# Cross-attention with residual, then top-2 routed mixture-of-experts feed-forward

A Trainium2 kernel in raw Bass, and a series of changes to it. Each change is traced through the code, then its result is given.

A setup phase transposes the weights, projects keys and values, and splits the side term. A loop over blocks of 512 rows then runs layer norm, the query projection, attention in 16 units, the residual, a second norm, gating and top-2 routing, and Pool scatters each normalised row twice into per-expert lists in DRAM. The same loop stages the expert weights and splits them into two fp16 parts. A second loop takes list tiles of 256 rows through the expert's two matrix products and adds the scaled results to `out` by indirect DMA. Each engine runs its own program, ordered across engines by counted semaphores and within an engine by `Chain`, which attaches an increment to an instruction and waits for it.

## The inputs

The reference program's inputs, by name, type and shape:

~~~text
x: float32 [2, 1024, 256]
ctx_1024: float32 [2, 77, 256]
condB_tau: float32 [2]
fside_BxS2_0: float32 [2, 77]
L0_xcond_Wq: float32 [256, 256]
L0_xcond_bq: float32 [256]
L0_xcond_Wk: float32 [256, 256]
L0_xcond_bk: float32 [256]
L0_xcond_Wv: float32 [256, 256]
L0_xcond_bv: float32 [256]
L0_xcond_Wo: float32 [256, 256]
L0_xcond_bo: float32 [256]
L0_ffn_gate_w: float32 [256, 8]
L0_ffn_fc_w: float32 [8, 256, 1024]
L0_ffn_proj_w: float32 [8, 1024, 256]
~~~

## The kernel

This version passes the check below.

~~~python
from contextlib import ExitStack
import concourse.bass as bass
from concourse import mybir
F32 = mybir.dt.float32
F16 = mybir.dt.float16
BF16 = mybir.dt.bfloat16
I32 = mybir.dt.int32
U32 = mybir.dt.uint32
ALU = mybir.AluOpType
ACT = mybir.ActivationFunctionType
AX = mybir.AxisListType
P = 128
LN_EPS = 1e-5
W_SCALE = 64.0
H = 16
LIST_TILE = 256
LIST_PAD = LIST_TILE
class Chain:
    def __init__(self, eng, sem, base=0):
        self.eng, self.sem, self.base, self.n = eng, sem, base, 0
    def __call__(self, ins):
        self.n += 1
        ins.then_inc(self.sem, 1)
        self.eng.wait_ge(self.sem, self.base + self.n)
def settle(eng, passed):
    eng.sem_inc(passed, 1)
def build(nc, x, ctx_in, tau, fside, Wq, bq, Wk, bk, Wv, bv, Wo, bo, gate_w, fc_w, proj_w, out):
    B, S, D = x.shape
    KV = ctx_in.shape[1]
    E, _, F = fc_w.shape
    DK = D // H
    N = B * S
    T = 4
    BLK = T * P
    NBLK = N // BLK
    HALVES = S // BLK
    KD = D // P
    NG = H // 4
    U = NG * T
    CAP = N + LIST_PAD
    NT = (2 * N + E * (LIST_TILE - 1)) // LIST_TILE
    DUMMY = E * CAP
    ROW = D + 2
    SUB = LIST_TILE // P
    NP = F // (2 * P)
    WE = 2 * KD * F
    MAXT = N // LIST_TILE
    CH = 512
    assert (KD, DK, SUB, F // P, NBLK) == (2, 16, 2, 8, B * HALVES) and 2 * E * 4 * CH == NBLK * U * CH
    assert E * KD * F * 2 == NBLK * U * CH
    lists = nc.dram_tensor("lists", (E * CAP + LIST_TILE, ROW), F32, kind="Internal").ap()
    with ExitStack() as es:
        def sb(name, shape, dt=F32):
            return es.enter_context(nc.sbuf_tensor(name, shape, dt))
        def sem(name):
            return es.enter_context(nc.semaphore(name))
        ps = es.enter_context(nc.psum_tensor("ps", [P, 8, 512], F32))
        SCORE, PROBT, OUTB, SUMB, ODD = [0, 1, 2, 3], [4, 5], 6, 7, [2, 3]
        HID, YB, XB = [0, 1, 2, 3], [4, 5], [6, 7]
        ident = sb("ident", [P, P])
        tri = sb("tri", [P, P], BF16)
        ones_bf = sb("ones_bf", [P, P], BF16)
        head_mask = sb("head_mask", [P, 2, 4])
        iota_e = sb("iota_e", [P, E])
        pad_rows = sb("pad_rows", [P, SUB, ROW])
        fcw = sb("fcw", [P, E * WE], F16)
        prw = sb("prw", [P, E * WE], F16)
        gate = sb("gate", [P, KD, E])
        wqT = sb("wqT", [P, KD, D])
        woT = sb("woT", [P, KD, D])
        bq_sb = sb("bq_sb", [P, KD])
        bk_sb = sb("bk_sb", [P, KD])
        bo_sb = sb("bo_sb", [P, D])
        tau4 = sb("tau4", [P, B])
        w_stage = sb("w_stage", [P, 2, CH])
        kT = sb("kT", [P, KD, B, KV])
        v = sb("v", [KV, B, D])
        kbd = sb("kbd", [P, KD, 2, 4, KV])
        vpad = sb("vpad", [KV, H, 2 * DK])
        ones_pad = sb("ones_pad", [KV, 2, 2 * DK])
        dparts = sb("dparts", [3, B, KV], BF16)
        dcur = sb("dcur", [3, 4, KV], BF16)
        tau_cur = sb("tau_cur", [P, 1])
        x_in = sb("x_in", [P, T, D])
        x1 = sb("x1", [P, T, D])
        xnT = sb("xnT", [P, KD, BLK])
        qT = sb("qT", [P, KD, BLK])
        attnT = sb("attnT", [P, KD, BLK])
        probs = sb("probs", [P, 3, 4, KV])
        nmax = sb("nmax", [P, 2, 4])
        arena = sb("arena", [P, 4096])
        rows = sb("rows", [P, T, 2, ROW])
        stats = sb("stats", [P, T, 6])
        mv = sb("mv", [P, T, 2])
        ln = sb("ln", [P, 6, T])
        top8 = sb("top8", [P, T, 8])
        top8_at = sb("top8_at", [P, T, 8], U32)
        which = sb("which", [P, 2, T])
        chosen = sb("chosen", [P, 2, T, E])
        chosen_bf = sb("chosen_bf", [P, T, E], BF16)
        place_t = sb("place_t", [P, T, E])
        place = sb("place", [P, E])
        list_base = sb("list_base", [1, E])
        pos = sb("pos", [P, 2, T], I32)
        tw = sb("tw", [P, 4, T])
        row_no = sb("row_no", [P, T])
        tab_j = sb("tab_j", [1, E, MAXT])
        tab_jw = sb("tab_jw", [1, E, MAXT])
        tab_t = sb("tab_t", [1, NT, E])
        tab_w = sb("tab_w", [1, 3, NT, E])
        tab_s = sb("tab_s", [1, 6, E])
        tab_r = sb("tab_r", [1, 2, NT])
        tile_row = sb("tile_row", [1, NT], I32)
        tile_w = sb("tile_w", [1, NT], I32)
        pad_at = sb("pad_at", [1, E], I32)
        w_nat = arena[:, 0:2048].rearrange("p (w m d) -> p w m d", w=4, m=KD)
        wkvT = arena[:, 2048:3072].rearrange("p (w k d) -> p w k d", w=2, k=KD)
        ctx_nat = arena[0:KV, 3072:3584].rearrange("p (b d) -> p b d", b=B)
        ctxT = arena[:, 3584:3584 + KD * B * KV].rearrange("p (k n) -> p k n", k=KD)
        bv_sb = attnT[0:KV, 0, 0:D]
        d_row = attnT[0:1, 1, 0:B * KV]
        d_rest = qT[0:1, :, 0:B * KV]
        d_bf = qT[0:1, 0, 256:512].bitcast(BF16)
        d_bf3 = xnT[0:1, 0, 0:256].bitcast(BF16)[:, 0:3 * B * KV]
        probsT = arena[0:KV, :].rearrange("p (s j n) -> p s j n", s=2, j=4)
        h16 = arena[:, 0:2048].bitcast(F16).rearrange("p (s c n) -> p s c n", s=4, c=2)
        h32 = arena[:, 2048:3072].rearrange("p (s n) -> p s n", s=2)
        xT16 = arena[:, 3072:4096].bitcast(F16).rearrange("p (s c n) -> p s c n", s=2, c=2)
        x_list = rows[:, 0:2, :, :]
        y = x_in[:, :, :].rearrange("p (s h) d -> p s h d", s=2)
        y_row = sb("y_row", [P, 2, SUB], I32)
        y_scale = sb("y_scale", [P, 2, SUB])
        ctx_loaded, w_loaded, b_loaded, f_loaded = sem("ctx_loaded"), sem("w_loaded"), sem("b_loaded"), sem("f_loaded")
        x_loaded = sem("x_loaded")
        stage_loaded = [sem("stage_loaded0"), sem("stage_loaded1")]
        out_stored = sem("out_stored")
        consts_ready = sem("consts_ready")
        setup_pe, setup_act, setup_dve = sem("setup_pe"), sem("setup_act"), sem("setup_dve")
        d_split, d_moved = sem("d_split"), sem("d_moved")
        batch_ready, x_bias_added = sem("batch_ready"), sem("x_bias_added")
        pool_chain, dve_setup, dve_chain, act_chain, dve_tab = (
            sem("pool_chain"), sem("dve_setup"), sem("dve_chain"), sem("act_chain"), sem("dve_tab"))
        hid_high, pool_passed, dve_passed = sem("hid_high"), sem("pool_passed"), sem("dve_passed")
        var_ready, rstd_ready, xn_ready = sem("var_ready"), sem("rstd_ready"), sem("xn_ready")
        xT_made, xT_act, xT_dve, q_made, q_ready = sem("xT_made"), sem("xT_act"), sem("xT_dve"), sem("q_made"), sem("q_ready")
        scores_made, shifted, probs_ready = sem("scores_made"), sem("shifted"), sem("probs_ready")
        pT_made, pT_copied, pv_made, attn_ready = sem("pT_made"), sem("pT_copied"), sem("pv_made"), sem("attn_ready")
        o_made, x1_ready = sem("o_made"), sem("x1_ready")
        rows_ready, rows_copied, logits_made = sem("rows_ready"), sem("rows_copied"), sem("logits_made")
        gap_ready, exp_ready, chosen_ready, ranks_made = sem("gap_ready"), sem("exp_ready"), sem("chosen_ready"), sem("ranks_made")
        pos_ready, scattered, rows_free = sem("pos_ready"), sem("scattered"), sem("rows_free")
        w_high, w_rest = sem("w_high"), sem("w_rest")
        tables_ready, pads_written = sem("tables_ready"), sem("pads_written")
        list_loaded = [sem("list_loaded0"), sem("list_loaded1")]
        lx_made, lx_high, lx_rest = sem("lx_made"), sem("lx_high"), sem("lx_rest")
        hid_made, gelu_ready, hid_split, y_made, y_ready = (
            sem("hid_made"), sem("gelu_ready"), sem("hid_split"), sem("y_made"), sem("y_ready"))
        y_added, taken, adds_before = sem("y_added"), sem("taken"), sem("adds_before")
        def units():
            return [(m, par, t, (2 * m + par) * T + t) for m in range(KD) for par in range(2) for t in range(T)]
        def stage_dram(e, g, t):
            if g % 2 == 0:
                k, half = divmod(t, 2)
                return fc_w[bass.ds(e, 1), k * P:(k + 1) * P, half * CH:(half + 1) * CH].rearrange("e p n -> p (e n)")
            return proj_w[bass.ds(e, 1), 2 * t * P:(2 * t + 2) * P, :].rearrange("e (h p) n -> p (e h) n", p=P)
        def stage_sb(u, g):
            s = w_stage[:, u % 2, :]
            return s if g % 2 == 0 else s.rearrange("p (h n) -> p h n", h=2)
        def split_dst(e, g, t, part):
            if g % 2 == 0:
                k, half = divmod(t, 2)
                return fcw[:, bass.ds(e * WE + (2 * k + part) * F + half * CH, CH)]
            w = prw[:, :].rearrange("p (f c n) -> p f c n", c=2, n=D)
            return w[:, bass.ds(e * (F // P) + 2 * t, 2), part, :]
        block = es.enter_context(nc.Block())
        @block.sync
        def _(sp):
            for i, w in enumerate((Wk, Wv, Wq, Wo)):
                sp.dma_start(w_nat[:, i], w.rearrange("(m p) d -> p m d", p=P)).then_inc(w_loaded, 16)
            sp.dma_start(ctx_nat, ctx_in.rearrange("b k d -> k b d")).then_inc(ctx_loaded, 16)
            sp.dma_start(d_row, fside.rearrange("(a b) k -> a (b k)", a=1)).then_inc(f_loaded, 16)
            sp.dma_start(bk_sb[:], bk.rearrange("(m p) -> p m", p=P), allow_slow_non_contiguous=True).then_inc(b_loaded, 16)
            sp.dma_start(bq_sb[:], bq.rearrange("(m p) -> p m", p=P), allow_slow_non_contiguous=True).then_inc(b_loaded, 16)
            sp.dma_start(bv_sb, bv.rearrange("(a d) -> a d", a=1).to_broadcast([KV, D])).then_inc(b_loaded, 16)
            sp.dma_start(bo_sb[:], bo.rearrange("(a d) -> a d", a=1).to_broadcast([P, D])).then_inc(b_loaded, 16)
            sp.dma_start(tau4[:], tau.rearrange("(a b) -> a b", a=1).to_broadcast([P, B])).then_inc(b_loaded, 16)
            sp.dma_start(gate[:], gate_w.rearrange("(k p) e -> p k e", p=P)).then_inc(b_loaded, 16)
            sp.wait_ge(consts_ready, 1)
            sp.dma_start(out[N:N + LIST_PAD, :].rearrange("(h p) d -> p h d", p=P), pad_rows[:, :, 0:D]).then_inc(out_stored, 16)
            sp.dma_start(lists[DUMMY:DUMMY + LIST_TILE, :].rearrange("(h p) r -> p h r", p=P), pad_rows[:]).then_inc(pads_written, 16)
            x_rows = x.rearrange("b s d -> (b s) d")
            with sp.Fori(0, NBLK) as k:
                sp.wait_ge(x1_ready, k + 1)
                sp.dma_start(x_in[:], x_rows[bass.ds(k * BLK, BLK), :].rearrange("(t p) d -> p t d", p=P)).then_inc(x_loaded, 16)
                for m, par, t, u in units():
                    g = 2 * m + par
                    sp.wait_ge(w_rest, U * k + u + 1)
                    sp.dma_start(stage_sb(u, g), stage_dram(2 * k + g // 2, g, t)).then_inc(stage_loaded[u % 2], 16)
                sp.wait_ge(x1_ready, k + 2)
                sp.dma_start(out[bass.ds(k * BLK, BLK), :].rearrange("(t p) d -> p t d", p=P), x1[:]).then_inc(out_stored, 16)
            sp.wait_ge(tables_ready, 1)
            for e in range(E):
                at = sp.value_load(pad_at[0:1, e:e + 1], min_val=e * CAP, max_val=e * CAP + N)
                sp.dma_start(lists[bass.ds(at, LIST_PAD), :].rearrange("(h p) r -> p h r", p=P), pad_rows[:]).then_inc(pads_written, 16)
            sp.wait_ge(pads_written, 16 * (E + 1))
            sp.wait_ge(scattered, 16 * 2 * T * NBLK)
            def load_tile(t, slot):
                at = sp.value_load(tile_row[0:1, bass.ds(t, 1)], min_val=0, max_val=DUMMY)
                sp.dma_start(x_list[:, slot], lists[bass.ds(at, LIST_TILE), :].rearrange("(h p) r -> p h r", p=P)).then_inc(list_loaded[slot], 16)
            load_tile(0, 0)
            load_tile(1, 1)
            with sp.Fori(0, (NT - 2) // 2) as i:
                for s in range(2):
                    sp.wait_ge(lx_made, 2 * i + s + 1)
                    sp.wait_ge(taken, 2 * i + s + 1)
                    load_tile(2 * i + s + 2, s)
            for t in range(2 + (NT - 2) // 2 * 2, NT):
                sp.wait_ge(lx_made, t - 1)
                sp.wait_ge(taken, t - 1)
                load_tile(t, t % 2)
            sp.wait_ge(out_stored, 16 * (NBLK + 1))
            sp.wait_ge(y_added, 16 * SUB * NT)
        @block.gpsimd
        def _(pool):
            link = Chain(pool, pool_chain)
            link(pool.memset(pad_rows[:], 0.0))
            link(pool.iota(pad_rows[:, :, D + 1:D + 2].bitcast(I32), pattern=[[P, SUB], [0, 1]], base=N, channel_multiplier=1))
            link(pool.memset(ident[:], 0.0))
            link(pool.affine_select(out=ident[:], in_=ident[:], compare_op=ALU.not_equal, fill=1.0, base=0,
                                    pattern=[[-1, P]], channel_multiplier=1))
            pool.sem_inc(consts_ready, 1)
            link(pool.memset(ones_bf[:], 1.0))
            link(pool.memset(tri[:], 1.0))
            link(pool.affine_select(out=tri[:], in_=tri[:], compare_op=ALU.is_gt, fill=0.0, base=0,
                                    pattern=[[1, P]], channel_multiplier=-1))
            link(pool.memset(head_mask[:], 1.0))
            link(pool.affine_select(out=head_mask[:], in_=head_mask[:], compare_op=ALU.is_ge, fill=0.0, base=0,
                                    pattern=[[-DK, 2], [-2 * DK, 4]], channel_multiplier=1))
            link(pool.affine_select(out=head_mask[:], in_=head_mask[:], compare_op=ALU.is_ge, fill=0.0, base=DK - 1,
                                    pattern=[[DK, 2], [2 * DK, 4]], channel_multiplier=-1))
            for dst, base_step in ((iota_e, 1), (place, CAP), (list_base, CAP)):
                link(pool.iota(dst[:], pattern=[[base_step, E]], base=0, channel_multiplier=0, allow_small_or_imprecise_dtypes=True))
            link(pool.iota(row_no[:], pattern=[[P, T]], base=0, channel_multiplier=1, allow_small_or_imprecise_dtypes=True))
            link(pool.iota(tab_j[:], pattern=[[0, E], [LIST_TILE, MAXT]], base=0, channel_multiplier=0, allow_small_or_imprecise_dtypes=True))
            link(pool.iota(tab_t[:], pattern=[[1, NT], [0, E]], base=0, channel_multiplier=0, allow_small_or_imprecise_dtypes=True))
            link(pool.memset(ones_pad[:], 0.0))
            link(pool.memset(vpad[:], 0.0))
            for par in range(2):
                link(pool.memset(ones_pad[:, par, par * DK:(par + 1) * DK], 1.0))
            pool.sem_inc(consts_ready, 1)
            pool.sem_inc(rows_free, 1)
            with pool.Fori(0, B) as b:
                pool.wait_ge(attn_ready, 2 * KD * b + 2 * KD)
                pool.wait_ge(setup_act, 7)
                pool.wait_ge(setup_dve, 2)
                for m in range(KD):
                    pool.tensor_tensor(kbd[:, m].rearrange("p a j k -> p (a j) k"),
                                       kT[:, m, bass.ds(b, 1), :].to_broadcast([P, 8, KV]),
                                       head_mask[:].rearrange("p a (j o) -> p (a j) o", o=1).to_broadcast([P, 8, KV]), ALU.mult)
                for par in range(2):
                    pool.tensor_copy(vpad[:, par::2, par * DK:(par + 1) * DK],
                                     v[:, bass.ds(b, 1), :].rearrange("p b (h d) -> p (b h) d", h=H)[:, par::2, :])
                pool.wait_ge(d_moved, 48)
                pool.tensor_copy(dcur[:], dparts[:, bass.ds(b, 1), :].to_broadcast([3, 4, KV])).then_inc(batch_ready, 1)
                with pool.Fori(0, HALVES) as half:
                    k = b * HALVES + half
                    pool.wait_ge(xn_ready, k + 1)
                    pool.tensor_tensor(x_in[:], x_in[:], bo_sb[:].rearrange("p (o d) -> p o d", o=1).to_broadcast([P, T, D]), ALU.add).then_inc(x_bias_added, 1)
                    pool.wait_ge(rows_ready, k + 1)
                    settle(pool, pool_passed)
                    pool.tensor_copy(rows[:, :, 1, 0:D], rows[:, :, 0, 0:D]).then_inc(rows_copied, 1)
                    pool.wait_ge(rows_copied, k + 1)
                    pool.wait_ge(pos_ready, k + 1)
                    settle(pool, pool_passed)
                    for s in range(2):
                        for t in range(T):
                            pool.indirect_dma_start(lists[:, :], bass.IndirectOffsetOnAxis(ap=pos[:, s, t:t + 1], axis=0),
                                                    rows[:, t, s, :], None).then_inc(scattered, 16)
                    pool.wait_ge(scattered, 16 * 2 * T * (k + 1))
                    pool.sem_inc(rows_free, 1)
            pool.wait_ge(out_stored, 16 * (NBLK + 1))
            def add_tile(t, s, first=False):
                if not first:
                    pool.wait_ge(y_added, 16 * SUB * t)
                pool.sem_inc(adds_before, 1)
                pool.wait_ge(y_ready, t + 1)
                settle(pool, pool_passed)
                for h in range(SUB):
                    pool.indirect_dma_start(out[:, :], bass.IndirectOffsetOnAxis(ap=y_row[:, s, h:h + 1], axis=0),
                                            y[:, s, h, :], None, compute_op=ALU.add).then_inc(y_added, 16)
            add_tile(0, 0, first=True)
            with pool.Fori(0, (NT - 1) // 2) as i:
                for s2 in range(2):
                    add_tile(2 * i + s2 + 1, (s2 + 1) % 2)
            pool.wait_ge(y_added, 16 * SUB * NT)
        @block.tensor
        def _(pe):
            pe.wait_ge(consts_ready, 1)
            pe.wait_ge(w_loaded, 64)
            for w in range(4):
                for k in range(KD):
                    for m in range(KD):
                        last = pe.transpose(ps[:, w, k * D + m * P:k * D + (m + 1) * P], w_nat[:, w, m, k * P:(k + 1) * P], ident[:])
                last.then_inc(setup_pe, 1)
            pe.wait_ge(ctx_loaded, 16)
            for k in range(KD):
                for b in range(B):
                    last = pe.transpose(ps[:, 4, (k * B + b) * KV:(k * B + b + 1) * KV], ctx_nat[:, b, k * P:(k + 1) * P], ident[0:KV, 0:KV])
            last.then_inc(setup_pe, 1)
            pe.wait_ge(setup_act, 5)
            for m in range(KD):
                for k in range(KD):
                    last = pe.matmul(ps[:, 5 + m, 0:B * KV], wkvT[:, 0, k, m * P:(m + 1) * P], ctxT[:, k, :], start=(k == 0), stop=(k == KD - 1))
                last.then_inc(setup_pe, 1)
            for b in range(B):
                for k in range(KD):
                    last = pe.matmul(ps[0:KV, 7 if b else 4, 0:D], ctxT[:, k, b * KV:(b + 1) * KV], wkvT[:, 1, k, :], start=(k == 0), stop=(k == KD - 1))
                last.then_inc(setup_pe, 1)
            pe.wait_ge(setup_act, 7)
            pe.wait_ge(setup_dve, 2)
            pe.wait_ge(consts_ready, 2)
            with pe.Fori(0, NBLK) as blk:
                def transposed(src, n):
                    for k in range(KD):
                        for t in range(T):
                            last = pe.transpose(ps[:, ODD[k], t * P:(t + 1) * P], rows[:, t, 0, k * P:(k + 1) * P], ident[:])
                        last.then_inc(xT_made, 1)
                    pe.wait_ge(xT_act, 2 * blk + n)
                    pe.wait_ge(xT_dve, 2 * blk + n)
                pe.wait_ge(xn_ready, blk + 1)
                transposed(rows, 1)
                for m in range(KD):
                    for k in range(KD):
                        last = pe.matmul(ps[:, ODD[m], :], wqT[:, k, m * P:(m + 1) * P], xnT[:, k, :], start=(k == 0), stop=(k == KD - 1))
                    last.then_inc(q_made, 1)
                pe.wait_ge(batch_ready, (blk + HALVES) // HALVES)
                def scores(u):
                    m, par, t, _ = units()[u]
                    if u == 0:
                        pe.wait_ge(q_ready, KD * blk + 1)
                    if u == 2:
                        pe.wait_ge(q_ready, KD * blk + KD)
                    if u >= len(SCORE):
                        pe.wait_ge(shifted, U * blk + u - len(SCORE) + 1)
                    o = ps[:, SCORE[u % len(SCORE)], 0:4 * KV]
                    pe.matmul(o, ones_bf[0:3, :], dcur[:].rearrange("p j k -> p (j k)"), start=True, stop=False)
                    pe.matmul(o, qT[:, m, t * P:(t + 1) * P], kbd[:, m, par].rearrange("p j k -> p (j k)"), start=False, stop=True).then_inc(scores_made, 1)
                def transpose_probs(u):
                    pe.wait_ge(probs_ready, U * blk + u + 1)
                    if u >= 2:
                        pe.wait_ge(pT_copied, U * blk + u - 1)
                    for j in range(4):
                        last = pe.transpose(ps[0:KV, PROBT[u % 2], j * P:(j + 1) * P], probs[:, u % 3, j, :], ident[:])
                    last.then_inc(pT_made, 1)
                def weigh_values(g):
                    m, par = divmod(g, 2)
                    pe.wait_ge(pT_copied, U * blk + T * (g + 1))
                    if g == 2:
                        pe.wait_ge(attn_ready, KD * blk + 1 + 2 * KD)
                    for bank, w in ((OUTB, None), (SUMB, ones_pad[:, par, :])):
                        for j in range(4):
                            wt = vpad[:, 8 * m + 2 * j + par, :] if w is None else w
                            last = pe.matmul(ps[2 * DK * j:2 * DK * (j + 1), bank, :], wt, probsT[:, g % 2, j, :], start=(par == 0), stop=(par == 1))
                    last.then_inc(pv_made, 1)
                scores(0)
                scores(1)
                for u in range(U):
                    if u + 2 < U:
                        scores(u + 2)
                    transpose_probs(u)
                    if u % T == 0 and u:
                        weigh_values(u // T - 1)
                weigh_values(NG - 1)
                pe.wait_ge(attn_ready, KD * blk + KD + 2 * KD)
                for t in range(T):
                    for m in range(KD):
                        last = pe.matmul(ps[:, ODD[t // 2], (t % 2) * D:(t % 2 + 1) * D], attnT[:, m, t * P:(t + 1) * P], woT[:, m, :],
                                         start=(m == 0), stop=(m == KD - 1))
                    if t % 2:
                        last.then_inc(o_made, 1)
                pe.wait_ge(rows_ready, blk + 1)
                transposed(rows, 2)
                for t in range(T):
                    for k in range(KD):
                        last = pe.matmul(ps[:, ODD[0], t * E:(t + 1) * E], xnT[:, k, t * P:(t + 1) * P], gate[:, k, :], start=(k == 0), stop=(k == KD - 1))
                last.then_inc(logits_made, 1)
                pe.wait_ge(chosen_ready, blk + 1)
                c = chosen_bf[:].rearrange("p t e -> p (t e)")
                pe.matmul(ps[:, ODD[0], 0:T * E], tri[:], c, start=True, stop=False, skip_group_check=True)
                for t in range(T - 1):
                    later = T - 1 - t
                    pe.matmul(ps[:, ODD[0], (t + 1) * E:T * E].rearrange("p (t e) -> p t e", e=E), ones_bf[:],
                              chosen_bf[:, t:t + 1, :].to_broadcast([P, later, E]), start=False, stop=(t == T - 2), skip_group_check=True)
                for t in range(T):
                    last = pe.matmul(ps[:, ODD[1], 0:E], ones_bf[:], chosen_bf[:, t, :], start=(t == 0), stop=(t == T - 1))
                last.then_inc(ranks_made, 1)
            pe.wait_ge(tables_ready, 1)
            pe.wait_ge(w_high, NBLK * U)
            pe.wait_ge(w_rest, NBLK * U + 2)
            def list_rows(t, s, n):
                pe.wait_ge(list_loaded[s], 16 * n)
                for k in range(KD):
                    for h in range(SUB):
                        last = pe.transpose(ps[:, XB[s], (k * SUB + h) * P:(k * SUB + h + 1) * P], x_list[:, s, h, k * P:(k + 1) * P], ident[:])
                last.then_inc(lx_made, 1)
            def hidden(t, s, step, w):
                if step == 0:
                    pe.wait_ge(lx_rest, t + 1)
                for f2 in range(2):
                    f = 2 * step + f2
                    o = ps[:, HID[step], f2 * LIST_TILE:(f2 + 1) * LIST_TILE]
                    n = 0
                    for k in range(KD):
                        for wp, xp in ((0, 0), (0, 1), (1, 0)):
                            last = pe.matmul(o, fcw[:, bass.ds(w + ((2 * k + wp) * F + f * P), P)],
                                             xT16[:, s, xp, k * LIST_TILE:(k + 1) * LIST_TILE], start=(n == 0), stop=(n == 3 * KD - 1))
                            n += 1
                last.then_inc(hid_made, 1)
            def outputs(t, s, step, w):
                pe.wait_ge(hid_split, NP * t + step + 1)
                for f2 in range(2):
                    for wp, hp in ((0, 0), (0, 1), (1, 0)):
                        for h in range(SUB):
                            first = (step, f2, wp, hp, h) == (0, 0, 0, 0, 0)
                            final = (step, f2, wp) == (NP - 1, 1, 1)
                            last = pe.matmul(ps[:, YB[s], h * D:(h + 1) * D],
                                             h16[:, step, hp, f2 * LIST_TILE + h * P:f2 * LIST_TILE + (h + 1) * P],
                                             prw[:, bass.ds(w + (2 * (2 * step + f2) + wp) * D, D)],
                                             start=first, stop=final, skip_group_check=True)
                if step == NP - 1:
                    last.then_inc(y_made, 1)
            def weights_of(t):
                return pe.value_load(tile_w[0:1, bass.ds(t, 1)], min_val=0, max_val=(E - 1) * WE)
            LAG = 2
            def tile(t, s, w_last, more=True):
                w = weights_of(t)
                for step in range(NP):
                    hidden(t, s, step, w)
                    if step == 1 and more:
                        list_rows(t + 1, 1 - s, (t + 3) // 2)
                    if step >= LAG:
                        outputs(t, s, step - LAG, w)
                    elif w_last is not None:
                        outputs(t - 1, 1 - s, NP - LAG + step, w_last)
            list_rows(0, 0, 1)
            tile(0, 0, None)
            with pe.Fori(0, (NT - 3) // 2) as i:
                for s2 in range(2):
                    tile(2 * i + (s2 + 1), 1 - s2, weights_of(2 * i + s2))
            for t in range(NT - 2, NT):
                tile(t, t % 2, weights_of(t - 1), more=t < NT - 1)
            w = weights_of(NT - 1)
            for step in range(NP - LAG, NP):
                outputs(NT - 1, (NT - 1) % 2, step, w)
        @block.scalar
        def _(act):
            for i, dst in enumerate((wkvT[:, 0], wkvT[:, 1], wqT[:], woT[:])):
                act.wait_ge(setup_pe, i + 1)
                act.copy(dst, ps[:, i, :].rearrange("p (k d) -> p k d", k=KD)).then_inc(setup_act, 1)
            act.wait_ge(setup_pe, 5)
            act.copy(ctxT, ps[:, 4, 0:KD * B * KV].rearrange("p (k n) -> p k n", k=KD)).then_inc(setup_act, 1)
            act.wait_ge(b_loaded, 96)
            for m in range(KD):
                act.wait_ge(setup_pe, 6 + m)
                act.activation(kT[:, m].rearrange("p b k -> p (b k)"), ps[:, 5 + m, 0:B * KV], ACT.Identity, bias=bk_sb[:, m:m + 1]).then_inc(setup_act, 1)
            for i in range(3):
                act.wait_ge(d_split, 1)
                act.dma_start(dparts[i:i + 1, :, :].rearrange("p b k -> p (b k)"), d_bf3[:, i * B * KV:(i + 1) * B * KV]).then_inc(d_moved, 16)
            with act.Fori(0, NBLK) as blk:
                link = Chain(act, act_chain, 2 * blk)
                def rsqrt_start(n):
                    act.wait_ge(var_ready, 2 * blk + n)
                    link(act.activation(ln[:, 1, :], ln[:, 0, :], ACT.Ln))
                    act.activation(ln[:, 2, :], ln[:, 1, :], ACT.Exp, scale=-0.5).then_inc(rstd_ready, 1)
                def copy_rows(n):
                    act.wait_ge(xT_made, 4 * blk + 2 * n - 1)
                    act.copy(xnT[:, 0, :], ps[:, ODD[0], :]).then_inc(xT_act, 1)
                rsqrt_start(1)
                copy_rows(1)
                def copy_probs(u):
                    act.wait_ge(pT_made, U * blk + u + 1)
                    g, t = divmod(u, T)
                    if g >= 2 and t == 0:
                        act.wait_ge(pv_made, NG * blk + g - 1)
                    act.copy(probsT[:, g % 2, :, t * P:(t + 1) * P], ps[0:KV, PROBT[u % 2], :].rearrange("p (j n) -> p j n", j=4)).then_inc(pT_copied, 1)
                for m, par, t, u in units():
                    g = 2 * m + par
                    act.wait_ge(shifted, U * blk + u + 1)
                    act.activation(probs[:, u % 3], probs[:, u % 3], ACT.Exp).then_inc(probs_ready, 1)
                    act.wait_ge(stage_loaded[u % 2], 16 * (U // 2 * blk + u // 2 + 1))
                    act.activation(split_dst(2 * blk + g // 2, g, t, 0), stage_sb(u, g), ACT.Copy, scale=W_SCALE).then_inc(w_high, 1)
                    if u >= 1:
                        copy_probs(u - 1)
                copy_probs(U - 1)
                rsqrt_start(2)
                copy_rows(2)
                act.wait_ge(gap_ready, blk + 1)
                act.activation(tw[:, 1, :], tw[:, 0, :], ACT.Exp).then_inc(exp_ready, 1)
            def row_high(t, s):
                act.wait_ge(lx_made, t + 1)
                act.copy(xT16[:, s, 0, :], ps[:, XB[s], :]).then_inc(lx_high, 1)
            def gelu(t, step, first=False):
                act.wait_ge(hid_made, NP * t + step + 1)
                if not (first and step < 2):
                    act.wait_ge(hid_split, NP * t + step - 1)
                act.activation(h32[:, step % 2, :], ps[:, HID[step], :], ACT.Gelu, scale=1.0 / W_SCALE).then_inc(gelu_ready, 1)
            def tile(t, s, first=False, more=True):
                for step in range(NP):
                    gelu(t, step, first)
                    if step == 1 and more:
                        row_high(t + 1, 1 - s)
            row_high(0, 0)
            tile(0, 0, first=True)
            with act.Fori(0, (NT - 3) // 2) as i:
                for s2 in range(2):
                    tile(2 * i + (s2 + 1), 1 - s2)
            for t in range(NT - 2, NT):
                tile(t, t % 2, more=t < NT - 1)
        @block.vector
        def _(dve):
            link = Chain(dve, dve_setup)
            dve.sem_inc(w_rest, 2)
            dve.sem_inc(x1_ready, 1)
            dve.sem_inc(attn_ready, 2 * KD)
            dve.wait_ge(f_loaded, 16)
            link(dve.tensor_scalar(d_rest[:, 0], d_row, 0.25, None, ALU.mult))
            link(dve.tensor_copy(d_bf3[:, 0:B * KV], d_rest[:, 0]))
            link(dve.tensor_tensor(d_rest[:, 1], d_rest[:, 0], d_bf3[:, 0:B * KV], ALU.subtract))
            link(dve.tensor_copy(d_bf3[:, B * KV:2 * B * KV], d_rest[:, 1]))
            link(dve.tensor_tensor(d_rest[:, 0], d_rest[:, 1], d_bf3[:, B * KV:2 * B * KV], ALU.subtract))
            dve.tensor_copy(d_bf3[:, 2 * B * KV:3 * B * KV], d_rest[:, 0]).then_inc(d_split, 1)
            dve.wait_ge(b_loaded, 96)
            for b in range(B):
                dve.wait_ge(setup_pe, 8 + b)
                dve.tensor_tensor(v[:, b, :], ps[0:KV, 7 if b else 4, 0:D], bv_sb, ALU.add).then_inc(setup_dve, 1)
            dve.wait_ge(d_moved, 48)
            dve.wait_ge(consts_ready, 2)
            DVE_CHAIN = 42
            with dve.Fori(0, NBLK) as blk:
                link = Chain(dve, dve_chain, DVE_CHAIN * blk)
                def normalise(src, n):
                    for t in range(T):
                        last = dve.bn_stats(stats[:, t, :], src[:, t, :])
                    link(last)
                    settle(dve, dve_passed)
                    for t in range(T):
                        last = dve.bn_aggr(mv[:, t, :], stats[:, t, :])
                    link(last)
                    dve.tensor_scalar(ln[:, 0, :], mv[:, :, 1], LN_EPS, None, ALU.add).then_inc(var_ready, 1)
                    dve.wait_ge(rstd_ready, 2 * blk + n)
                    link(dve.tensor_tensor(ln[:, 3, :], ln[:, 2, :], ln[:, 2, :], ALU.mult))
                    link(dve.tensor_tensor(ln[:, 4, :], ln[:, 3, :], ln[:, 0, :], ALU.mult))
                    link(dve.tensor_scalar(ln[:, 3, :], ln[:, 4, :], -0.5, 1.5, ALU.mult, ALU.add))
                    link(dve.tensor_tensor(ln[:, 5, :], ln[:, 3, :], ln[:, 2, :], ALU.mult))
                    for t in range(T):
                        last = dve.tensor_scalar(rows[:, t, 0, 0:D], src[:, t, :], mv[:, t, 0:1], ln[:, 5, t:t + 1], ALU.subtract, ALU.mult)
                    return last
                def copy_rows(n):
                    dve.wait_ge(xT_made, 4 * blk + 2 * n)
                    dve.tensor_copy(xnT[:, 1, :], ps[:, ODD[1], :]).then_inc(xT_dve, 1)
                dve.wait_ge(x_loaded, 16 * (blk + 1))
                dve.wait_ge(rows_free, blk + 1)
                normalise(x_in, 1).then_inc(xn_ready, 1)
                copy_rows(1)
                link(dve.tensor_scalar(tau_cur[:], tau4[:, bass.ds(blk // HALVES, 1)], 0.25, None, ALU.mult))
                for m in range(KD):
                    dve.wait_ge(q_made, KD * blk + m + 1)
                    dve.tensor_scalar(qT[:, m, :], ps[:, ODD[m], :], bq_sb[:, m:m + 1], tau_cur[:, 0:1], ALU.add, ALU.mult).then_inc(q_ready, 1)
                def weight_rest(u):
                    g, t = divmod(u, T)
                    dve.wait_ge(w_high, U * blk + u + 1)
                    dve.scalar_tensor_tensor(out=split_dst(2 * blk + g // 2, g, t, 1), in0=stage_sb(u, g), scalar=W_SCALE,
                                             in1=split_dst(2 * blk + g // 2, g, t, 0), op0=ALU.mult, op1=ALU.subtract).then_inc(w_rest, 1)
                def divide(m):
                    dve.wait_ge(pv_made, NG * blk + 2 * m + 2)
                    link(dve.reciprocal(attnT[:, m, :], ps[:, SUMB, :]))
                    dve.tensor_tensor(attnT[:, m, :], ps[:, OUTB, :], attnT[:, m, :], ALU.mult).then_inc(attn_ready, 1)
                for m, par, t, u in units():
                    s = ps[:, SCORE[u % len(SCORE)], 0:4 * KV].rearrange("p (j k) -> p j k", j=4)
                    dve.wait_ge(scores_made, U * blk + u + 1)
                    link(dve.tensor_reduce(nmax[:, u % 2, :], s, AX.X, ALU.max, negate=True))
                    if u >= 3:
                        dve.wait_ge(pT_made, U * blk + u - 2)
                    dve.tensor_tensor(probs[:, u % 3], s, nmax[:, u % 2, :].rearrange("p (j o) -> p j o", o=1).to_broadcast([P, 4, KV]), ALU.add).then_inc(shifted, 1)
                    if u >= 1:
                        weight_rest(u - 1)
                    if u == 2 * T + 2:
                        divide(0)
                weight_rest(U - 1)
                divide(1)
                dve.wait_ge(x_bias_added, blk + 1)
                dve.wait_ge(out_stored, 16 * (blk + 1))
                for i in range(2):
                    dve.wait_ge(o_made, 2 * blk + i + 1)
                    last = dve.tensor_tensor(x1[:, 2 * i:2 * i + 2, :], ps[:, ODD[i], :].rearrange("p (t d) -> p t d", t=2), x_in[:, 2 * i:2 * i + 2, :], ALU.add)
                last.then_inc(x1_ready, 1)
                dve.wait_ge(x1_ready, blk + 2)
                normalise(x1, 2).then_inc(rows_ready, 1)
                copy_rows(2)
                dve.wait_ge(logits_made, blk + 1)
                settle(dve, dve_passed)
                lg = ps[:, ODD[0], 0:T * E].rearrange("p (t e) -> p t e", t=T)
                for t in range(T):
                    last = dve.max(top8[:, t, :], lg[:, t, :])
                link(last)
                settle(dve, dve_passed)
                for t in range(T):
                    last = dve.max_index(top8_at[:, t, :], top8[:, t, :], lg[:, t, :])
                link(last)
                dve.tensor_tensor(tw[:, 0, :], top8[:, :, 1], top8[:, :, 0], ALU.subtract).then_inc(gap_ready, 1)
                link(dve.tensor_copy(which[:].rearrange("p s t -> p t s"), top8_at[:, :, 0:2]))
                for s in range(2):
                    last = dve.tensor_tensor(chosen[:, s], which[:, s, :].rearrange("p (t o) -> p t o", o=1).to_broadcast([P, T, E]),
                                             iota_e[:].rearrange("p (o e) -> p o e", o=1).to_broadcast([P, T, E]), ALU.is_equal)
                link(last)
                dve.tensor_tensor(chosen_bf[:], chosen[:, 0], chosen[:, 1], ALU.add).then_inc(chosen_ready, 1)
                dve.wait_ge(exp_ready, blk + 1)
                link(dve.tensor_scalar(tw[:, 2, :], tw[:, 1, :], 1.0, None, ALU.add))
                link(dve.reciprocal(tw[:, 3, :], tw[:, 2, :]))
                dve.tensor_copy(rows[:, :, 0, D], tw[:, 3, :])
                dve.tensor_tensor(rows[:, :, 1, D], tw[:, 1, :], tw[:, 3, :], ALU.mult)
                for s in range(2):
                    last = dve.tensor_copy(rows[:, :, s, D + 1].bitcast(I32), row_no[:])
                link(last)
                dve.tensor_scalar(row_no[:], row_no[:], float(BLK), None, ALU.add)
                dve.wait_ge(ranks_made, blk + 1)
                link(dve.tensor_tensor(place_t[:], ps[:, ODD[0], 0:T * E].rearrange("p (t e) -> p t e", t=T),
                                       place[:].rearrange("p (o e) -> p o e", o=1).to_broadcast([P, T, E]), ALU.add))
                for s in range(2):
                    last = dve.tensor_tensor(chosen[:, s], chosen[:, s], place_t[:], ALU.mult)
                link(last)
                for s in range(2):
                    last = dve.tensor_reduce(which[:, s, :], chosen[:, s], AX.X, ALU.add)
                link(last)
                dve.tensor_copy(pos[:], which[:]).then_inc(pos_ready, 1)
                link(dve.tensor_tensor(place[:], ps[:, ODD[1], 0:E], place[:], ALU.add))
                chain_steps = link.n
            assert chain_steps == DVE_CHAIN, chain_steps
            link = Chain(dve, dve_tab)
            length, tiles, end, begin, shift, one = (tab_s[:, i, :] for i in range(6))
            dve.memset(one, 1.0)
            dve.tensor_copy(pad_at[:], place[0:1, :])
            link(dve.tensor_tensor(length, place[0:1, :], list_base[:], ALU.subtract))
            link(dve.tensor_tensor(tab_jw[:], length.rearrange("p (e o) -> p e o", o=1).to_broadcast([1, E, MAXT]), tab_j[:], ALU.is_gt))
            link(dve.tensor_reduce(tiles, tab_jw[:], AX.X, ALU.add))
            link(dve.tensor_tensor_scan(end, one, tiles, 0.0, ALU.mult, ALU.add))
            link(dve.tensor_tensor(begin, end, tiles, ALU.subtract))
            link(dve.tensor_scalar(shift, begin, -float(LIST_TILE), -float(DUMMY), ALU.mult, ALU.add))
            link(dve.tensor_tensor(shift, shift, list_base[:], ALU.add))
            def over_tiles(row):
                return row.rearrange("p (o e) -> p o e", o=1).to_broadcast([1, NT, E])
            dve.tensor_tensor(tab_w[:, 0], over_tiles(begin), tab_t[:], ALU.is_le)
            link(dve.tensor_tensor(tab_w[:, 1], over_tiles(end), tab_t[:], ALU.is_le))
            dve.tensor_reduce(tab_r[:, 0, :], tab_w[:, 1], AX.X, ALU.add)
            dve.tensor_tensor(tab_w[:, 0], tab_w[:, 0], tab_w[:, 1], ALU.subtract)
            link(dve.scalar_tensor_tensor(out=tab_w[:, 2], in0=tab_t[:], scalar=float(LIST_TILE), in1=over_tiles(shift), op0=ALU.mult, op1=ALU.add))
            link(dve.tensor_tensor(tab_w[:, 2], tab_w[:, 2], tab_w[:, 0], ALU.mult))
            link(dve.tensor_reduce(tab_r[:, 1, :], tab_w[:, 2], AX.X, ALU.add))
            dve.tensor_scalar(tile_row[:], tab_r[:, 1, :], float(DUMMY), None, ALU.add)
            link(dve.tensor_scalar(tile_w[:], tab_r[:, 0, :], float(E - 1), float(WE), ALU.min, ALU.mult))
            dve.sem_inc(tables_ready, 1)
            def row_rest(t, s):
                dve.wait_ge(lx_high, t + 1)
                dve.tensor_tensor(xT16[:, s, 1, :], ps[:, XB[s], :], xT16[:, s, 0, :], ALU.subtract).then_inc(lx_rest, 1)
            def take_weights(t, s, n, first=False):
                dve.wait_ge(list_loaded[s], 16 * n)
                if not first:
                    dve.wait_ge(adds_before, t)
                dve.tensor_copy(y_row[:, s, :], x_list[:, s, :, D + 1].bitcast(I32))
                dve.tensor_scalar(y_scale[:, s, :], x_list[:, s, :, D], 1.0 / W_SCALE, None, ALU.mult).then_inc(taken, 1)
            def split_hidden(t, step):
                dve.wait_ge(gelu_ready, NP * t + step + 1)
                dve.tensor_copy(h16[:, step, 0, :], h32[:, step % 2, :]).then_inc(hid_high, 1)
                dve.wait_ge(hid_high, NP * t + step + 1)
                dve.tensor_tensor(h16[:, step, 1, :], h32[:, step % 2, :], h16[:, step, 0, :], ALU.subtract).then_inc(hid_split, 1)
            def results(t, s):
                dve.wait_ge(y_made, t + 1)
                for h in range(SUB):
                    last = dve.tensor_scalar(y[:, s, h, :], ps[:, YB[s], h * D:(h + 1) * D], y_scale[:, s, h:h + 1], None, ALU.mult)
                last.then_inc(y_ready, 1)
            def tile(t, s, first=False, more=True):
                for step in range(NP):
                    split_hidden(t, step)
                    if step == 1:
                        take_weights(t, s, (t + 2) // 2, first)
                        if more:
                            row_rest(t + 1, 1 - s)
                        if not first:
                            results(t - 1, 1 - s)
            row_rest(0, 0)
            tile(0, 0, first=True)
            with dve.Fori(0, (NT - 3) // 2) as i:
                for s2 in range(2):
                    tile(2 * i + (s2 + 1), 1 - s2)
            for t in range(NT - 2, NT):
                tile(t, t % 2, more=t < NT - 1)
            results(NT - 1, (NT - 1) % 2)
_INS = ['x', 'ctx_1024', 'condB_tau', 'fside_BxS2_0', 'L0_xcond_Wq', 'L0_xcond_bq', 'L0_xcond_Wk', 'L0_xcond_bk',
        'L0_xcond_Wv', 'L0_xcond_bv', 'L0_xcond_Wo', 'L0_xcond_bo', 'L0_ffn_gate_w', 'L0_ffn_fc_w', 'L0_ffn_proj_w']
def kernel(**inputs):
    import numpy as _np
    import concourse.bacc as _bacc
    from concourse import mybir as _mybir
    from concourse.bass_utils import run_bass_kernel_spmd as _run
    nc = _bacc.Bacc("TRN2", target_bir_lowering=False, num_devices=1)
    arrays, args = {}, []
    for name in _INS:
        a = _np.ascontiguousarray(inputs[name])
        arrays[f"in_{name}"] = a
        args.append(nc.dram_tensor(f"in_{name}", a.shape, _mybir.dt.from_np(a.dtype), kind="ExternalInput").ap())
    b, s, d = arrays["in_x"].shape
    args.append(nc.dram_tensor("out", (b * s + LIST_PAD, d), F32, kind="ExternalOutput").ap())
    build(nc, *args)
    r = _run(nc, [arrays], core_ids=[0])
    return r.results[0]["out"][:b * s].reshape(b, s, d)
~~~

## The check

Each version is built for the chip and then run in the instruction-level simulator with its race detector on. The run must end, and the outputs must be finite and agree with the reference within bounds. A version can fail by a data race (a PSUM bank conflict among them), a semaphore race, a deadlock, NaN or inf, wrong values, a read of memory that it has not written, or a refusal by the build. The simulator fills memory that was never written with NaN and refuses most reads of bytes that still belong to an earlier tile.

## Change 1, to the kernel above

~~~diff
--- before.py
+++ after.py
@@ -140,7 +140,7 @@
         batch_ready, x_bias_added = sem("batch_ready"), sem("x_bias_added")
         pool_chain, dve_setup, dve_chain, act_chain, dve_tab = (
             sem("pool_chain"), sem("dve_setup"), sem("dve_chain"), sem("act_chain"), sem("dve_tab"))
-        hid_high, pool_passed, dve_passed = sem("hid_high"), sem("pool_passed"), sem("dve_passed")
+        hid_high = sem("hid_high")
         var_ready, rstd_ready, xn_ready = sem("var_ready"), sem("rstd_ready"), sem("xn_ready")
         xT_made, xT_act, xT_dve, q_made, q_ready = sem("xT_made"), sem("xT_act"), sem("xT_dve"), sem("q_made"), sem("q_ready")
         scores_made, shifted, probs_ready = sem("scores_made"), sem("shifted"), sem("probs_ready")
@@ -261,17 +261,16 @@
                     pool.tensor_copy(vpad[:, par::2, par * DK:(par + 1) * DK],
                                      v[:, bass.ds(b, 1), :].rearrange("p b (h d) -> p (b h) d", h=H)[:, par::2, :])
                 pool.wait_ge(d_moved, 48)
-                pool.tensor_copy(dcur[:], dparts[:, bass.ds(b, 1), :].to_broadcast([3, 4, KV])).then_inc(batch_ready, 1)
+                pool.tensor_copy(dcur[:], dparts[:, bass.ds(b, 1), :].to_broadcast([3, 4, KV]))
+                pool.tensor_scalar(tau_cur[:], tau4[:, bass.ds(b, 1)], 0.25, None, ALU.mult).then_inc(batch_ready, 1)
                 with pool.Fori(0, HALVES) as half:
                     k = b * HALVES + half
                     pool.wait_ge(xn_ready, k + 1)
                     pool.tensor_tensor(x_in[:], x_in[:], bo_sb[:].rearrange("p (o d) -> p o d", o=1).to_broadcast([P, T, D]), ALU.add).then_inc(x_bias_added, 1)
                     pool.wait_ge(rows_ready, k + 1)
-                    settle(pool, pool_passed)
                     pool.tensor_copy(rows[:, :, 1, 0:D], rows[:, :, 0, 0:D]).then_inc(rows_copied, 1)
                     pool.wait_ge(rows_copied, k + 1)
                     pool.wait_ge(pos_ready, k + 1)
-                    settle(pool, pool_passed)
                     for s in range(2):
                         for t in range(T):
                             pool.indirect_dma_start(lists[:, :], bass.IndirectOffsetOnAxis(ap=pos[:, s, t:t + 1], axis=0),
@@ -284,7 +283,6 @@
                     pool.wait_ge(y_added, 16 * SUB * t)
                 pool.sem_inc(adds_before, 1)
                 pool.wait_ge(y_ready, t + 1)
-                settle(pool, pool_passed)
                 for h in range(SUB):
                     pool.indirect_dma_start(out[:, :], bass.IndirectOffsetOnAxis(ap=y_row[:, s, h:h + 1], axis=0),
                                             y[:, s, h, :], None, compute_op=ALU.add).then_inc(y_added, 16)
@@ -535,14 +533,13 @@
                 dve.tensor_tensor(v[:, b, :], ps[0:KV, 7 if b else 4, 0:D], bv_sb, ALU.add).then_inc(setup_dve, 1)
             dve.wait_ge(d_moved, 48)
             dve.wait_ge(consts_ready, 2)
-            DVE_CHAIN = 42
+            DVE_CHAIN = 41
             with dve.Fori(0, NBLK) as blk:
                 link = Chain(dve, dve_chain, DVE_CHAIN * blk)
                 def normalise(src, n):
                     for t in range(T):
                         last = dve.bn_stats(stats[:, t, :], src[:, t, :])
                     link(last)
-                    settle(dve, dve_passed)
                     for t in range(T):
                         last = dve.bn_aggr(mv[:, t, :], stats[:, t, :])
                     link(last)
@@ -562,7 +559,7 @@
                 dve.wait_ge(rows_free, blk + 1)
                 normalise(x_in, 1).then_inc(xn_ready, 1)
                 copy_rows(1)
-                link(dve.tensor_scalar(tau_cur[:], tau4[:, bass.ds(blk // HALVES, 1)], 0.25, None, ALU.mult))
+                dve.wait_ge(batch_ready, (blk + HALVES) // HALVES)
                 for m in range(KD):
                     dve.wait_ge(q_made, KD * blk + m + 1)
                     dve.tensor_scalar(qT[:, m, :], ps[:, ODD[m], :], bq_sb[:, m:m + 1], tau_cur[:, 0:1], ALU.add, ALU.mult).then_inc(q_ready, 1)
@@ -598,12 +595,10 @@
                 normalise(x1, 2).then_inc(rows_ready, 1)
                 copy_rows(2)
                 dve.wait_ge(logits_made, blk + 1)
-                settle(dve, dve_passed)
                 lg = ps[:, ODD[0], 0:T * E].rearrange("p (t e) -> p t e", t=T)
                 for t in range(T):
                     last = dve.max(top8[:, t, :], lg[:, t, :])
                 link(last)
-                settle(dve, dve_passed)
                 for t in range(T):
                     last = dve.max_index(top8_at[:, t, :], top8[:, t, :], lg[:, t, :])
                 link(last)
~~~

The change removes every `settle` call with `pool_passed` and `dve_passed`, moves the `tau_cur` computation from the Vector engine to Pool under `batch_ready`, and lowers `DVE_CHAIN` to 41. Two things are to be checked: whether each instruction that followed a `settle` is still ordered after its producers, and whether `tau_cur` is written after `tau4` lands and rewritten only after its last `qT` read.

`settle` is the single line `eng.sem_inc(passed, 1)`: it increments and holds nothing back, and no engine waits on `pool_passed` or `dve_passed`. The waits stay. On Pool the copy of `rows` follows `rows_ready`, the scatters follow `rows_copied` and `pos_ready`, and the adds follow `y_ready`. On Vector `bn_aggr` follows the link on `bn_stats`, `dve.max` follows `logits_made`, and `max_index` follows the link on `dve.max`.

`tau4` is one of six loads that bring `b_loaded` to 96. Scalar waits for 96 before its sixth and seventh `setup_act` increments, and Pool waits for 7. The new `tensor_scalar` carries `batch_ready`, and Vector waits for the batch number plus one. Each Pool core is strict FIFO (the Trainium skill, "TensorE: Matmul & The Clock Gate"), and this instruction spans all 128 partitions, so its completion also covers `kbd`, `vpad` and `dcur` for PE.

Pool leaves a batch after `rows_ready` of its last block. That follows `divide`, which needs scores gated by `q_ready`, so every `qT` read of `tau_cur` is over. Links fall from 42 to 41, as `DVE_CHAIN` says.

Verdict: it passes the check.

Result: the version passed the check.

## Change 2, to the kernel above

~~~diff
--- before.py
+++ after.py
@@ -535,7 +535,7 @@
                 dve.tensor_tensor(v[:, b, :], ps[0:KV, 7 if b else 4, 0:D], bv_sb, ALU.add).then_inc(setup_dve, 1)
             dve.wait_ge(d_moved, 48)
             dve.wait_ge(consts_ready, 2)
-            DVE_CHAIN = 42
+            DVE_CHAIN = 41
             with dve.Fori(0, NBLK) as blk:
                 link = Chain(dve, dve_chain, DVE_CHAIN * blk)
                 def normalise(src, n):
@@ -562,7 +562,7 @@
                 dve.wait_ge(rows_free, blk + 1)
                 normalise(x_in, 1).then_inc(xn_ready, 1)
                 copy_rows(1)
-                link(dve.tensor_scalar(tau_cur[:], tau4[:, bass.ds(blk // HALVES, 1)], 0.25, None, ALU.mult))
+                dve.wait_ge(batch_ready, (blk + HALVES) // HALVES)
                 for m in range(KD):
                     dve.wait_ge(q_made, KD * blk + m + 1)
                     dve.tensor_scalar(qT[:, m, :], ps[:, ODD[m], :], bq_sb[:, m:m + 1], tau_cur[:, 0:1], ALU.add, ALU.mult).then_inc(q_ready, 1)
~~~

The change replaces the Vector engine's linked `tensor_scalar` on `tau_cur` with a wait on `batch_ready` and lowers `DVE_CHAIN` from 42 to 41. Two things are to be checked: whether the links made in one pass of the block loop number exactly `DVE_CHAIN`, and whether `tau_cur` holds the scaled `tau4` value of the current batch when the `qT` instructions read it.

Each `normalise` makes six links, so two make 12. The 16 units link `nmax` once each, and `divide` adds 2. The routing part links 11 times, from `dve.max` to the update of `place`. The sum is 41, so the assert holds, and the base `DVE_CHAIN * blk` agrees with the semaphore at the start of each block.

The removed line was the writer of `tau_cur`, a scaled column of `tau4`. What stands in its place waits for `batch_ready`. Pool raises that count with `pool.tensor_copy(dcur[:], ...)`, after writing `kbd` and `vpad`; those three buffers are what the count announces. The reader is unchanged: both `qT` instructions take `tau_cur[:, 0:1]` as their multiplier.

In block 0, `batch_ready` reaches 1 once Pool's setup waits pass, and `q_made` reaches 1 after the first query projection. The `tensor_scalar` for `m` = 0 then starts and reads 128 values of `tau_cur` that have never been written. The simulator stops there. A chip would scale the queries by leftover SBUF bytes.

Verdict: it reads memory that it has not written, or goes out of bounds.

Result: the version read memory that it had not written, or went out of bounds.

~~~text
RuntimeError: Attempt to read data for sbuf tensor tau_cur (id: 29) accessed memory that's uninitialized
~~~

## Change 3, to the kernel above

~~~diff
--- before.py
+++ after.py
@@ -603,7 +603,6 @@
                 for t in range(T):
                     last = dve.max(top8[:, t, :], lg[:, t, :])
                 link(last)
-                settle(dve, dve_passed)
                 for t in range(T):
                     last = dve.max_index(top8_at[:, t, :], top8[:, t, :], lg[:, t, :])
                 link(last)
@@ -630,9 +629,8 @@
                     last = dve.tensor_tensor(chosen[:, s], chosen[:, s], place_t[:], ALU.mult)
                 link(last)
                 for s in range(2):
-                    last = dve.tensor_reduce(which[:, s, :], chosen[:, s], AX.X, ALU.add)
-                link(last)
-                dve.tensor_copy(pos[:], which[:]).then_inc(pos_ready, 1)
+                    last = dve.tensor_reduce(pos[:, s, :], chosen[:, s], AX.X, ALU.add)
+                last.then_inc(pos_ready, 1)
                 link(dve.tensor_tensor(place[:], ps[:, ODD[1], 0:E], place[:], ALU.add))
                 chain_steps = link.n
             assert chain_steps == DVE_CHAIN, chain_steps
~~~

The change drops the `settle` before `dve.max_index` and has `tensor_reduce` write `pos` directly, without the linked step through `which` and the `tensor_copy`. Two things are to be checked: whether `pos` receives the right integer row numbers before `pos_ready` releases the scatters, and whether the number of links in one block equals `DVE_CHAIN`.

`pos` is declared `sb("pos", [P, 2, T], I32)`, while `which` and `chosen` take the default `F32`. In the starting kernel the row sums go into `which`, and `dve.tensor_copy(pos[:], which[:])` makes them integers. Now `dve.tensor_reduce(pos[:, s, :], chosen[:, s], AX.X, ALU.add)` sums straight into int32. The builder accepts an adding reduction into float32, as with `tiles` and `tab_r`, and refuses one whose output is an integer type unless `nc.allow_low_precision` covers it. The instruction for `s` = 0 is refused as the Vector program is traced.

This is the builder's rule. `chosen` keeps one expert's place per row and choice, and the Trainium skill's VectorE page has the engine compute in fp32, so the sum would come to no harm on a chip. The dropped `settle` is only an increment; `link(last)` on `dve.max` still orders `max_index`.

The link count holds a second fault. One `link(last)` is gone, leaving 41 links against `DVE_CHAIN = 42`. That assert stands after the loop body, so the reduction inside the body is met first.

Verdict: the build refuses it.

Result: the version was refused by the build.

~~~text
ValueError: Not accumulating in float32! This might be a precision bug. Fix or silence `with nc.allow_low_precision(reason=...):`
  line 711, in kernel: build(nc, *args)
  line 519, in build: @block.vector
  line 632, in _: last = dve.tensor_reduce(pos[:, s, :], chosen[:, s], AX.X, ALU.add)
~~~

## Change 4, on top of change 1

~~~diff
--- before.py
+++ after.py
@@ -22,8 +22,6 @@
         self.n += 1
         ins.then_inc(self.sem, 1)
         self.eng.wait_ge(self.sem, self.base + self.n)
-def settle(eng, passed):
-    eng.sem_inc(passed, 1)
 def build(nc, x, ctx_in, tau, fside, Wq, bq, Wk, bk, Wv, bv, Wo, bo, gate_w, fc_w, proj_w, out):
     B, S, D = x.shape
     KV = ctx_in.shape[1]
@@ -179,8 +177,8 @@
                 sp.dma_start(w_nat[:, i], w.rearrange("(m p) d -> p m d", p=P)).then_inc(w_loaded, 16)
             sp.dma_start(ctx_nat, ctx_in.rearrange("b k d -> k b d")).then_inc(ctx_loaded, 16)
             sp.dma_start(d_row, fside.rearrange("(a b) k -> a (b k)", a=1)).then_inc(f_loaded, 16)
-            sp.dma_start(bk_sb[:], bk.rearrange("(m p) -> p m", p=P), allow_slow_non_contiguous=True).then_inc(b_loaded, 16)
-            sp.dma_start(bq_sb[:], bq.rearrange("(m p) -> p m", p=P), allow_slow_non_contiguous=True).then_inc(b_loaded, 16)
+            sp.dma_start(bk_sb[:], bk.rearrange("(m p) -> p m", p=P)).then_inc(b_loaded, 16)
+            sp.dma_start(bq_sb[:], bq.rearrange("(m p) -> p m", p=P)).then_inc(b_loaded, 16)
             sp.dma_start(bv_sb, bv.rearrange("(a d) -> a d", a=1).to_broadcast([KV, D])).then_inc(b_loaded, 16)
             sp.dma_start(bo_sb[:], bo.rearrange("(a d) -> a d", a=1).to_broadcast([P, D])).then_inc(b_loaded, 16)
             sp.dma_start(tau4[:], tau.rearrange("(a b) -> a b", a=1).to_broadcast([P, B])).then_inc(b_loaded, 16)
~~~

The change deletes the `settle` function and drops the `allow_slow_non_contiguous=True` argument from the loads of `bk_sb` and `bq_sb`. Two things are to be checked: whether no call to `settle` is left in `build`, and whether the build accepts the element-strided `bk` and `bq` loads without that argument.

The function held one line, `eng.sem_inc(passed, 1)`. The kernel had six calls, three in the Pool program and three in the Vector program, and the version it starts from had already dropped all six. Deleting the definition therefore leaves no name unresolved.

`bk` holds KD * P = 256 fp32 values. `bk.rearrange("(m p) -> p m", p=P)` makes the outer dimension 128 elements at step 1 and the last dimension 2 elements at step 128. The two values bound for one partition of `bk_sb` lie 512 bytes apart, so every run is a single element. The Trainium skill's DMA page says that such a last dimension lowers to one descriptor per element. In this raw Bass kernel the builder refuses a load of this form when nothing in the call or around it states that the slowness is accepted, and the removed argument was that statement.

The other loads in this program end in a contiguous dimension, such as `"(m p) d -> p m d"`. The `bq` load has the same fault one line later, so `bk` is met first. The rule is the builder's: 256 tiny descriptors would be slow on a chip and harm nothing.

Verdict: the build refuses it.

Result: the version was refused by the build.

~~~text
ValueError: Your last dimension for in_L0_xcond_bk ap.ap=[[1, 128], [128, 2]] isn't contiguous! This results in O(n) DMAs for 1 element each. Fix or silence with `dma_start(..., allow_slow_non_contiguous=True)` or `with nc.allow_non_contiguous_dma(reason=...)`, which add [1, 1] padding
  line 706, in kernel: build(nc, *args)
  line 174, in build: @block.sync
  line 180, in _: sp.dma_start(bk_sb[:], bk.rearrange("(m p) -> p m", p=P)).then_inc(b_loaded, 16)
~~~

## Change 5, on top of change 1

~~~diff
--- before.py
+++ after.py
@@ -22,8 +22,6 @@
         self.n += 1
         ins.then_inc(self.sem, 1)
         self.eng.wait_ge(self.sem, self.base + self.n)
-def settle(eng, passed):
-    eng.sem_inc(passed, 1)
 def build(nc, x, ctx_in, tau, fside, Wq, bq, Wk, bk, Wv, bv, Wo, bo, gate_w, fc_w, proj_w, out):
     B, S, D = x.shape
     KV = ctx_in.shape[1]
@@ -533,7 +531,7 @@
                 dve.tensor_tensor(v[:, b, :], ps[0:KV, 7 if b else 4, 0:D], bv_sb, ALU.add).then_inc(setup_dve, 1)
             dve.wait_ge(d_moved, 48)
             dve.wait_ge(consts_ready, 2)
-            DVE_CHAIN = 41
+            DVE_CHAIN = 40
             with dve.Fori(0, NBLK) as blk:
                 link = Chain(dve, dve_chain, DVE_CHAIN * blk)
                 def normalise(src, n):
@@ -625,9 +623,8 @@
                     last = dve.tensor_tensor(chosen[:, s], chosen[:, s], place_t[:], ALU.mult)
                 link(last)
                 for s in range(2):
-                    last = dve.tensor_reduce(which[:, s, :], chosen[:, s], AX.X, ALU.add)
-                link(last)
-                dve.tensor_copy(pos[:], which[:]).then_inc(pos_ready, 1)
+                    last = dve.tensor_reduce(pos[:, s, :], chosen[:, s], AX.X, ALU.add)
+                last.then_inc(pos_ready, 1)
                 link(dve.tensor_tensor(place[:], ps[:, ODD[1], 0:E], place[:], ALU.add))
                 chain_steps = link.n
             assert chain_steps == DVE_CHAIN, chain_steps
~~~

The change deletes the `settle` function, has `tensor_reduce` write `pos` directly in place of the linked step through `which`, and lowers `DVE_CHAIN` to 40. Two things are to be checked: whether `pos` holds the right int32 row numbers, complete for both choices, when `pos_ready` is raised, and whether one block makes exactly `DVE_CHAIN` links.

The destination of the new reduction is `pos`, created with `I32`; its source `chosen[:, s]` is `F32`. The version it starts from summed into the float32 `which`, waited on a link, and let `tensor_copy` turn the result into integers. With `pos` as the output of an `ALU.add` reduction the sum is accumulated into an integer type. The builder demands float32 there, which the kernel's remaining adding reductions, into `tab_r` and into `tiles`, satisfy. It raises at the pass with `s` = 0, before `last.then_inc(pos_ready, 1)` is reached.

The refusal is a precision guard. Each row of `chosen[:, s]` has been masked to one expert, and VectorE computes in fp32 internally by the Trainium skill's VectorE page, so the chip's integers would not suffer.

The count itself is right: 12 links in the two norms, 16 for `nmax`, 2 in `divide` and 10 in routing make 40, equal to `DVE_CHAIN`. The deleted `settle` had lost its six callers in the version it starts from. The build still ends at the reduction.

Verdict: the build refuses it.

Result: the version was refused by the build.

~~~text
ValueError: Not accumulating in float32! This might be a precision bug. Fix or silence `with nc.allow_low_precision(reason=...):`
  line 705, in kernel: build(nc, *args)
  line 515, in build: @block.vector
  line 626, in _: last = dve.tensor_reduce(pos[:, s, :], chosen[:, s], AX.X, ALU.add)
~~~
